# A change to a kernel

A Trainium2 kernel in Tile. Each change is traced through the code before it is run; then its result is given, and at the end why.

## The inputs

From the reference program:

~~~python
kernel_name = 'mk_seq_preln_d2_jaxref_r8_1abd85'
~~~

The reference program's inputs, by name, type and shape:

~~~text
L0_attn_z: float32 [2, 1024, 128]
L0_attn_wq: float32 [128, 64]
L0_attn_wk: float32 [128, 64]
L0_attn_wv: float32 [128, 64]
L0_attn_fcq_w: float32 [64, 1024]
L0_attn_fcq_b: float32 [1024]
L0_attn_fck_w: float32 [64, 1024]
L0_attn_fck_b: float32 [1024]
L0_attn_fcv_w: float32 [64, 1024]
L0_attn_fcv_b: float32 [1024]
L0_attn_fco_w: float32 [1024, 128]
L0_attn_fco_b: float32 [128]
L0_ffn_router_w: float32 [8, 128]
L0_ffn_up_proj: float32 [8, 128, 256]
L0_ffn_down_proj: float32 [8, 128, 128]
L1_attn_W_kv_down: float32 [128, 128]
L1_attn_W_k_up: float32 [128, 128]
L1_attn_W_v_up: float32 [128, 128]
L1_attn_W_q: float32 [128, 128]
L1_attn_W_q_rope: float32 [128, 32]
L1_attn_W_k_rope: float32 [128, 32]
L1_attn_W_o: float32 [128, 128]
L1_ffn_Wr1: float32 [128, 32]
L1_ffn_br1: float32 [32]
L1_ffn_Wr2: float32 [32, 8]
L1_ffn_br2: float32 [8]
L1_ffn_Ws1: float32 [128, 512]
L1_ffn_bs1: float32 [512]
L1_ffn_Ws2: float32 [512, 128]
L1_ffn_bs2: float32 [128]
L1_ffn_We1: float32 [8, 128, 512]
L1_ffn_be1: float32 [8, 512]
L1_ffn_We2: float32 [8, 512, 128]
L1_ffn_be2: float32 [8, 128]
~~~

## The kernel

This version passes the check below. Parts that the changes do not touch are left out, as marked.

~~~python
import math
from contextlib import ExitStack
import concourse.bass as bass
import concourse.tile as tile
from concourse import mybir
# ... lines 6 to 11 stand in the diff
ET = mybir.EngineType
P = 128
C = 128
NB = 2
T = 1024
NT = T // P
QB = 512
NQB = T // QB
TPB = QB // P
H0, D0 = 16, 64
# ... lines 22 to 27 stand in the diff
    return ap.to_broadcast(list(shape))
@with_exitstack
def two_layers(ctx, tc, a, out):
    nc = tc.nc
    const = ctx.enter_context(tc.tile_pool(name="const", bufs=1))
    psum = {}
    def enter_psum(stack, ns, nt, na):
        for k, bufs in (("s", ns), ("t", nt), ("a", na)):
            psum[k] = stack.enter_context(tc.tile_pool(name=f"ps{k}", bufs=bufs, space=bass.MemoryType.PSUM))
    small = ctx.enter_context(tc.tile_pool(name="small", bufs=4))
    def wide():
        return psum["s"].tile([P, 2 * QB], F32, tag="s", name="ps_s")
    def bank():
        return psum["t"].tile([P, QB], F32, tag="t", name="ps_t")
    def acc_bank():
# ... lines 43 to 49 stand in the diff
        xb = const.tile([P, NT, C], F32, tag=f"x{b}", name=f"x{b}")
        src = a["x"][b].rearrange("(t p) c -> p t c", p=P)
        for n in range(NQB):
            nc.sync.dma_start(out=xb[:, n * TPB:(n + 1) * TPB, :], in_=src[:, n * TPB:(n + 1) * TPB, :])
        xs.append(xb)
    ident = const.tile([P, P], F32, tag="ident", name="ident")
    make_identity(nc, ident)
    ones_row = const.tile([1, P], F32, tag="ones_row", name="ones_row")
# ... lines 58 to 66 stand in the diff
        for t in range(NT):
            nc.vector.bn_stats(stats[:, t, :], xb[:, t, :])
            nc.vector.bn_aggr(mv[:, t, :], stats[:, t, :])
            if t % 2 == 1:
                yield
        std = small.tile([P, NT], F32, tag="std", name="std", bufs=2)
# ... lines 73 to 79 stand in the diff
                yield
# ... lines 81 to 87 stand in the diff
            nc.scalar.copy(lnT[:, n * 2 * P:(n + 1) * 2 * P], ps[:, :2 * P])
    def layernorm_T(b, pool):
        got = []
# ... lines 91 to 109 stand in the diff
        def pick(values, tag):
            m, r = t2(f"r_m{tag}"), t2(f"r_k{tag}")
            eq, hot = t3("r_eq"), t3(f"r_h{tag}")
            nc.vector.tensor_reduce(m[:, :, 0], values, AX.X, ALU.max)
            nc.vector.tensor_tensor(eq, values, bc(m, shape), ALU.is_equal)
            nc.vector.tensor_tensor(eq, eq, rank3, ALU.mult)
            nc.vector.tensor_reduce(r[:, :, 0], eq, AX.X, ALU.max)
# ... lines 117 to 125 stand in the diff
            nc.scalar.activation(g2, den, AF.Exp, scale=0.5)
            nc.vector.tensor_scalar(den, g2, 1.0, None, ALU.add)
            nc.vector.reciprocal(g1, den)
            nc.vector.tensor_tensor(g2, g2, g1, ALU.mult)
        else:
            nc.vector.tensor_tensor(den, m1, m2, ALU.add)
# ... lines 132 to 137 stand in the diff
        gT = pool.tile([NE, T], F32, tag="gT", name="gT", bufs=2)
        for n in range(NQB):
            ps = bank()
            for q in range(TPB):
# ... lines 142 to 147 stand in the diff
            nc.tensor.transpose(ps[:, q * P:(q + 1) * P], oT[:, q * P:(q + 1) * P], ident)
        xv = xs[b][:, n * TPB:(n + 1) * TPB, :].rearrange("p t c -> p (t c)")
        nc.vector.tensor_tensor(xv, ps, xv, ALU.add)
    def run_skewed(steps, skew):
        waiting = []
        for first, second in steps:
            got = first()
            waiting.append((second, got))
            if len(waiting) > skew:
                f, g = waiting.pop(0)
                f(g)
        for f, g in waiting:
            f(g)
    with ExitStack() as st:
        enter_psum(st, 2, 3, 1)
        w0 = st.enter_context(tc.tile_pool(name="w0", bufs=1))
        a0 = st.enter_context(tc.tile_pool(name="a0", bufs=1))
        dr = st.enter_context(tc.tile_pool(name="dr0", bufs=2, space=bass.MemoryType.DRAM))
        NP = H0 // 2
        wqk = load(w0, "wqk", [C, 2 * D0], a["wqk"], nc.scalar)
        wv = load(w0, "wv", [C, D0], a["wv"], nc.scalar)
        fcqk = w0.tile([P, H0 * D0], F32, tag="fcqk", name="fcqk")
        for h, k in enumerate(("fcq", "fck")):
            nc.scalar.dma_start(out=fcqk[h * D0:(h + 1) * D0, :], in_=a[k][:D0, :])
        fcv = load(w0, "fcv", [D0, H0 * D0], a["fcv"][:D0, :], nc.scalar)
        bias = {}
        for k in "qkv":
            bias[k] = load(w0, f"b{k}", [P, NP], a[f"fc{k}"][D0:D0 + 1, :].rearrange("o (j p) -> p (o j)", p=P),
# ... lines 176 to 185 stand in the diff
            lnT = got[0]
            zqk = a0.tile([P, T], F32, tag="zqk", name="zqk", bufs=2)
            zv = a0.tile([P, NT, D0], F32, tag="zv", name="zv", bufs=2)
            lat[b] = zqk, zv
            for n in range(NQB):
                yield
                cols = slice(n * QB, (n + 1) * QB)
                ps = bank()
                nc.tensor.matmul(ps, wqk, lnT[:, cols], start=True, stop=True)
                nc.vector.tensor_copy(zqk[:, cols], ps)
            yield
            ps = bank()
            for t in range(NT):
                nc.tensor.matmul(ps[:, t * D0:(t + 1) * D0], lnT[:, t * P:(t + 1) * P], wv, start=True, stop=True)
            nc.scalar.copy(zv.rearrange("p t d -> p (t d)"), ps)
        def output_weights():
            fcvT = w0.tile([P, NP, D0], F32, tag="fcvT", name="fcvT")
            ps = bank()
            for j in range(NP):
                nc.tensor.transpose(ps[:, j * D0:(j + 1) * D0], fcv[:, j * P:(j + 1) * P], ident[:D0, :D0])
            nc.vector.tensor_copy(fcvT.rearrange("p j d -> p (j d)"), ps)
            for n in range(2):
                yield
                ps = bank()
                for q in range(NP // 2):
                    j = n * NP // 2 + q
                    for h in range(2):
                        rows = slice(h * D0, (h + 1) * D0)
# ... lines 214 to 216 left out
        def output_bias():
# ... lines 218 to 221 left out
            row = w0.tile([1, C], F32, tag="obrow", name="obrow")
# ... lines 223 to 229 left out
        def project_qk(b, pr, n):
# ... lines 231 to 234 left out
            z, cols = lat[b][0], slice(n * QB, (n + 1) * QB)
            got = []
            for h in range(2):
                ps = bank()
                rows = slice(h * D0, (h + 1) * D0)
# ... lines 240 to 245 left out
        N = len(units)
        probs, probsT, sums, recips, accs, aoTs = {}, {}, {}, {}, {}, {}
        def scores(i):
            b, pr, qt = units[i]
            qk = pairs[b, pr]
            s = [wide(), wide()]
            for n in range(2):
                for h in range(2):
                    rows = slice(h * D0, (h + 1) * D0)
# ... lines 255 to 261 left out
        def exponentials(i, s, nmx):
            b, pr, qt = units[i]
# ... lines 264 to 275 left out
        def scale(key, rs):
# ... lines 277 to 279 left out
            rows = small.tile([2 * NT, P], F32, tag="rsT0", name="rsT0", bufs=2)
            nc.scalar.copy(rows, ps[:2 * NT, :P])
            r = a0.tile([P, T], F32, tag="recip", name="recip", bufs=2)
            flat = dr.tile([2, T], F32, tag="flat", name="flat")
# ... lines 284 to 298 left out
        def values(i):
            b, pr, qt = units[i]
# ... lines 301 to 303 left out
            acc, zv = accs[key], lat[b][1]
            cols = slice(qt % TPB * P, (qt % TPB + 1) * P)
# ... lines 306 to 315 left out
        def project_out(b, t0, nt, js):
# ... lines 317 to 322 left out
            xv = xs[b][:, t0:t0 + nt, :].rearrange("p t c -> p (t c)")
            nc.vector.tensor_tensor(xv, ps[:, :nt * C], xv, ALU.add)
        with tc.manual_schedule(engines={ET.PE, ET.DVE, ET.Activation}):
# ... lines 326 to 332 left out
            for i in range(N + 3):
# ... lines 334 to 359 left out
                b, pr, qt = units[i]
# ... lines 361 to 378 left out
    w1 = ctx.enter_context(tc.tile_pool(name="w1", bufs=1))
    wkv = load(w1, "wkv", [C, C], a["w_kv_down"], nc.sync)
    wqk1 = {}
    for k in "qk":
        w = w1.tile([C, 3, 2, 64], F32, tag=f"w{k}1", name=f"w{k}1")
        for g in range(2):
            src = a[f"w{k}1"][g]
            nc.sync.dma_start(out=w[:, g, :, :32], in_=src[:, :64].rearrange("c (o d) -> c o d", o=2))
            for o in range(2):
                nc.sync.dma_start(out=w[:, g, o, 32:], in_=src[:, 64:96])
                nc.sync.dma_start(out=w[:, 2, o, g * 32:(g + 1) * 32], in_=src[:, 96:128])
        wqk1[k] = w
    wv1 = load(w1, "wv1", [C, H1 * D1], a["w_v_up"], nc.sync)
    wo1 = load(w1, "wo1", [H1 * D1, C], a["w_o"], nc.sync)
    cosT = w1.tile([P, T], F32, tag="cosT", name="cosT")
    sinT = w1.tile([P, T], F32, tag="sinT", name="sinT")
    hmask = w1.tile([P, 4], F32, tag="hmask", name="hmask")
    for o in range(2):
        rows, rot = slice(o * 64, o * 64 + 32), slice(o * 64 + 32, o * 64 + 64)
        nc.gpsimd.memset(cosT[rows, :], 1.0)
        nc.gpsimd.memset(sinT[rows, :], 0.0)
        nc.sync.dma_start(out=cosT[rot, :], in_=a["c_rope"][:32, :])
        nc.sync.dma_start(out=sinT[rot, :], in_=a["c_rope"][32:, :])
        nc.sync.dma_start(out=hmask[rows, :], in_=a["c_hmask"][:32, :4])
        nc.gpsimd.memset(hmask[rot, :], 1.0)
# ... lines 404 to 420 stand in the diff
            rps = bank()
            for t in range(NT):
                nc.tensor.matmul(rps[:, t * NE:(t + 1) * NE], lnT[:, t * P:(t + 1) * P], router0,
                                 start=True, stop=True)
            gT = top2(rps[:, :NT * NE].rearrange("p (t e) -> p t e", e=NE), f0, False)
            for n in range(NQB):
                cols = slice(n * QB, (n + 1) * QB)
                acc = acc_bank()
                def first(e):
                    s, gb = wide(), bank()
                    for i in range(2):
                        nc.tensor.matmul(s[:, i * QB:(i + 1) * QB], up0[:, e, i * P:(i + 1) * P],
                                         lnT[:, cols], start=True, stop=True)
                    nc.tensor.matmul(gb, sel[:, e, :], gT[:, cols], start=True, stop=True)
                    h = f0.tile([P, QB], F32, tag="h", name="h", bufs=4)
                    nc.scalar.activation(h, s[:, :QB], AF.Silu)
                    nc.vector.tensor_tensor(h, h, s[:, QB:], ALU.mult)
                    nc.vector.tensor_tensor(h, h, gb, ALU.mult)
                    return h
                def second(h, e):
                    nc.tensor.matmul(acc, down0[:, e, :], h, start=(e == 0), stop=(e == NE - 1))
                run_skewed([(lambda e=e: first(e), lambda h, e=e: second(h, e)) for e in range(NE)], 1)
                oT = f0.tile([C, QB], F32, tag="oT", name="oT", bufs=2)
                nc.scalar.copy(oT, acc)
                add_transposed(b, n, oT)
# ... lines 446 to 457 stand in the diff
            lnT = got[0]
            ckv = a1.tile([C, T], F32, tag="ckv", name="ckv")
            for n in range(NQB):
                yield
                cols = slice(n * QB, (n + 1) * QB)
                ps = bank()
# ... lines 464 to 471 stand in the diff
                for n in range(NQB):
                    yield
                    cols = slice(n * QB, (n + 1) * QB)
                    rot = a1.tile([P, QB], F32, tag="rot", name="rot", bufs=2)
                    for m, dst, table in ((2, rot, sinT), (0, o[0][:, cols], cosT), (1, o[1][:, cols], cosT)):
                        ps = bank()
                        nc.tensor.matmul(ps, w[:, m, :], src[:, cols], start=True, stop=True)
# ... lines 479 to 495 stand in the diff
        def short(i):
            return i < N and units[i][1] < TPB
        def scores(i):
            b, qt, pr = units[i]
            nk = (qt + 1) * P
            if short(i):
                both = wide()
                s = [both[:, h * QB:(h + 1) * QB] for h in range(2)]
            else:
                s = [wide(), wide()]
            for n in range((nk + QB - 1) // QB):
# ... lines 507 to 514 stand in the diff
            nmx = small.tile([P, 1], F32, tag="nmx", name="nmx", bufs=4)
            nc.vector.tensor_tensor_reduce(s[:, :nk], s[:, :nk], cmask[:, T - nk:], -1.0, 3e38,
                                           ALU.add, ALU.min, nmx)
            return nmx
        def exponentials(i, s, nmx):
            b, qt, pr = units[i]
            nk = (qt + 1) * P
            if pr == 0:
                sums[b, qt] = small.tile([P, H1], F32, tag="ssum1", name="ssum1", bufs=2)
            p = a1.tile([P, 2, T], F32, tag="p", name="p", bufs=2)
            probs[i] = p
            for h in range(2):
                head = pr // 4 * 8 + h * 4 + pr % 4
                nc.scalar.activation(p[:, h, :nk], s[h][:, :nk], AF.Exp, bias=nmx[h], scale=-1.0,
                                     accum_out=sums[b, qt][:, head:head + 1])
        def blocks(i):
            return [(h, j) for h in range(2) for j in range(units[i][1] + 1)]
        def fill(i, f):
            ps = bank()
            for c, (h, j) in enumerate(blocks(i)[4 * f:4 * f + 4]):
                nc.tensor.transpose(ps[:, c * P:(c + 1) * P], probs[i][:, h, j * P:(j + 1) * P], ident)
            return ps
        def evict(i, f, ps, copy):
            n = min(4, len(blocks(i)) - 4 * f)
            copy(probsT[i][:, 4 * f:4 * f + n, :], ps[:, :n * P].rearrange("p (j q) -> p j q", q=P))
        def reciprocals(key):
            rs = small.tile([P, H1], F32, tag="rs1", name="rs1", bufs=2)
            nc.vector.reciprocal(rs, sums.pop(key))
            full = small.tile([P, H1, D1], F32, tag="rsw1", name="rsw1", bufs=2)
            nc.vector.tensor_copy(full, bc(rs.unsqueeze(2), [P, H1, D1]))
            return full
        def spread(key, full):
            ps = bank()
            nc.tensor.matmul(ps[:, :P], full.rearrange("p h d -> p (h d)"), ident, start=True, stop=True)
            r = small.tile([P, P], F32, tag="recip1", name="recip1", bufs=2)
            nc.scalar.copy(r, ps[:, :P])
            recips[key] = r
        def values(i):
            b, qt, pr = units[i]
            if pr == 0:
                accs[b, qt] = acc_bank()
            acc = accs[b, qt]
# ... lines 557 to 563 stand in the diff
            if pr == 7:
                aoT = small.tile([H1 * D1, P], F32, tag="ao1", name="ao1", bufs=2)
                nc.vector.tensor_tensor(aoT, acc[:, :P], recips.pop((b, qt)), ALU.mult)
                outs[b, qt] = aoT
        def project_out(b, qt):
            ps = bank()
            nc.tensor.matmul(ps[:, :C], outs.pop((b, qt)), wo1, start=True, stop=True)
            xv = xs[b][:, qt, :]
            nc.vector.tensor_tensor(xv, ps[:, :C], xv, ALU.add)
# ... lines 573 to 582 stand in the diff
                issued[i] = s, [maximum(i, s[0]), maximum(i, s[1])]
            for i in range(N + 3):
                ends = units[i - 1][:2] if 1 <= i <= N and units[i - 1][2] == 7 else None
                ahead = short(i) and short(i + 1)
                if i < N and i not in issued:
                    if ahead:
                        issue(i)
                    else:
                        s = scores(i)
                if ahead:
                    issue(i + 1)
                ps = []
                if 1 <= i <= N:
                    nf = (len(blocks(i - 1)) + 3) // 4
                    probsT[i - 1] = a1.tile([P, 2 * NT, P], F32, tag="pT", name="pT", bufs=2)
                    for f in range(nf):
                        ps.append(fill(i - 1, f))
                        if f == 0 and not short(i - 1):
                            evict(i - 1, 0, ps[0], nc.scalar.copy)
                if i < N:
# ... lines 603 to 608 left out
                if ps:
                    del probs[i - 1]
                    if short(i - 1):
                        turn = nf == 1 and i % 2 == 0
                        evict(i - 1, 0, ps[0], nc.scalar.copy if turn else nc.vector.tensor_copy)
                        if nf > 1:
                            evict(i - 1, 1, ps[1], nc.scalar.copy)
                    else:
                        for f in range(1, nf):
                            evict(i - 1, f, ps[f], nc.scalar.copy if f == 3 else nc.vector.tensor_copy)
                if 2 <= i <= N + 1:
                    values(i - 2)
                    if units[i - 2] == (0, NT - 1, 7):
                        spread_values(1)
                if ends:
# ... lines 624 to 693 stand in the diff
        return np.asarray(v).reshape(1, -1)
    def rotary(w):
        w = np.asarray(w)
        return [w, w[:, DR // 2:], w[:, :DR // 2]]
    def heads_and_rotary(w, r):
        w = np.asarray(w)
        return np.stack([np.concatenate([w[:, g * 64:(g + 1) * 64], *rotary(r)], 1) for g in range(2)])
    a0 = {k: np.asarray(i[f"L0_attn_{k}"]) for k in
          ("z", "wq", "wk", "wv", "fcq_w", "fcq_b", "fck_w", "fck_b", "fcv_w", "fcv_b", "fco_w", "fco_b")}
    f1 = {k: np.asarray(i[f"L1_ffn_{k}"]) for k in
          ("Wr1", "br1", "Wr2", "br2", "Ws1", "bs1", "Ws2", "bs2", "We1", "be1", "We2", "be2")}
    a = {
        "x": a0["z"], "wqk": np.concatenate([a0["wq"], a0["wk"]], 1), "wv": a0["wv"],
        "fco_w": a0["fco_w"], "fco_b": row(a0["fco_b"]),
        "router_w": np.asarray(i["L0_ffn_router_w"]).T,
        "up_proj": i["L0_ffn_up_proj"], "down_proj": i["L0_ffn_down_proj"],
# ... lines 710 to 712 left out
        "wr1": f1["Wr1"], "br1": f1["br1"].reshape(-1, 1),
# ... lines 714 to 725 left out
    hmask = np.zeros((64 + DR, 8), f)
# ... lines 727 to 745 left out
~~~

## The check

Each version is built for the chip and then run in the instruction-level simulator with its race detector on. The run must end, and the outputs must be finite and agree with the reference within bounds. A version can fail by a data race, a semaphore race, a deadlock, NaN or inf, wrong values, a read of memory that it has not written, or a refusal by the build. The simulator fills memory that was never written with NaN and refuses most reads of bytes that still belong to an earlier tile. Tile gives a tile its slot at its first write; tiles of one tag take their slots in the order in which the code first writes them, while other ready work may be reordered; a deadlock over slots is found when the kernel is built.

## Change 1, to the kernel above

~~~diff
--- before.py
+++ after.py
@@ -6,6 +6,8 @@
 from concourse._compat import with_exitstack
 from concourse.masks import make_identity
 F32 = mybir.dt.float32
+I32 = mybir.dt.int32
+U32 = mybir.dt.uint32
 AF = mybir.ActivationFunctionType
 ALU = mybir.AluOpType
 AX = mybir.AxisListType
@@ -22,6 +24,7 @@
 H1, D1, DR = 16, 8, 32
 NE = 8
 NI = 4
+NS = (2 * T - NE) // P + NE
 EPS = 1e-5
 NEG = -1e30
 def bc(ap, shape):
@@ -43,7 +46,8 @@
         return psum["a"].tile([P, QB], F32, tag="a", name="ps_a")
     def load(pool, name, shape, src, eng):
         t = pool.tile(list(shape), F32, tag=name, name=name)
-        eng.dma_start(out=t, in_=src)
+        eng.dma_start(out=t if len(src.shape) == 2 else t.rearrange("p (a b) -> p a b", b=src.shape[-1])
+                      if len(shape) == 2 else t, in_=src)
         return t
     xs = []
     for b in range(NB):
@@ -58,9 +62,15 @@
     nc.vector.memset(ones_row, 1.0)
     eps_col = const.tile([P, 1], F32, tag="eps_col", name="eps_col")
     nc.vector.memset(eps_col, EPS)
-    sel = const.tile([NE, NE, P], F32, tag="sel", name="sel")
+    upper = load(const, "upper", [P, P], a["c_causal"], nc.scalar)
+    nc.vector.tensor_scalar(upper, upper, 0.0, None, ALU.is_lt)
+    ones = const.tile([P, P], F32, tag="ones", name="ones")
+    nc.vector.memset(ones, 1.0)
+    late0 = ctx.enter_context(ExitStack())
+    f0w = late0.enter_context(tc.tile_pool(name="f0w", bufs=1, side="right"))
+    sel = f0w.tile([NE, NE, P], F32, tag="sel", name="sel")
     nc.vector.tensor_copy(sel, bc(ident[:NE, :NE].unsqueeze(2), [NE, NE, P]))
-    def layernorm_steps(b, pool, got, bufs=2):
+    def layernorm_steps(b, pool, got, bufs=2, tag="lnT", keep=None):
         xb = xs[b]
         stats = small.tile([P, NT, 6], F32, tag="bnst", name="bnst", bufs=2)
         mv = small.tile([P, NT, 2], F32, tag="bnmv", name="bnmv", bufs=2)
@@ -73,7 +83,7 @@
         nc.scalar.activation(std, mv[:, :, 1], AF.Sqrt, bias=eps_col)
         rstd = small.tile([P, NT], F32, tag="rstd", name="rstd", bufs=2)
         nc.vector.reciprocal(rstd, std)
-        lnT = pool.tile([C, T], F32, tag="lnT", name="lnT", bufs=bufs)
+        lnT = pool.tile([C, T], F32, tag=tag, name=tag, bufs=bufs)
         got.append(lnT)
         for n in range(NT // 2):
             if n:
@@ -81,7 +91,7 @@
             ps = bank()
             for q in range(2):
                 t = n * 2 + q
-                y = small.tile([P, C], F32, tag="lny", name="lny", bufs=3)
+                y = keep[:, t, :] if keep is not None else small.tile([P, C], F32, tag="lny", name="lny", bufs=3)
                 nc.vector.tensor_scalar(y, xb[:, t, :], mv[:, t, 0:1], rstd[:, t:t + 1],
                                         ALU.subtract, ALU.mult)
                 nc.tensor.transpose(ps[:, q * P:(q + 1) * P], y, ident)
@@ -91,19 +101,18 @@
         for _ in layernorm_steps(b, pool, got):
             pass
         return got[0]
-    def top2(logits_ps, pool, softmax_of_top):
+    def picks(lg, softmax_of_top, got):
         shape = [P, NT, NE]
         def t3(tag):
             return small.tile(shape, F32, tag=tag, name=tag, bufs=1)
         def t2(tag):
             return small.tile([P, NT, 1], F32, tag=tag, name=tag, bufs=1)
-        lg = t3("r_lg")
-        nc.vector.tensor_copy(lg, logits_ps)
         mx, ssum, rs = t2("r_mx"), t2("r_sum"), t2("r_rs")
         nc.vector.tensor_reduce(mx[:, :, 0], lg, AX.X, ALU.max)
         nc.vector.tensor_tensor(lg, lg, bc(mx, shape), ALU.subtract)
         pr = t3("r_pr")
         nc.scalar.activation(pr, lg, AF.Exp)
+        yield
         nc.vector.tensor_reduce(ssum[:, :, 0], pr, AX.X, ALU.add)
         nc.vector.reciprocal(rs, ssum)
         nc.vector.tensor_tensor(pr, pr, bc(rs, shape), ALU.mult)
@@ -117,9 +126,11 @@
             nc.vector.tensor_tensor(hot, eq, bc(r, shape), ALU.is_equal)
             return m, hot
         m1, hot1 = pick(pr, "1")
+        yield
         rest = t3("r_rest")
         nc.vector.scalar_tensor_tensor(rest, hot1, -2.0, pr, ALU.mult, ALU.add)
         m2, hot2 = pick(rest, "2")
+        yield
         g1, g2, den = t2("r_g1"), t2("r_g2"), t2("r_den")
         if softmax_of_top:
             nc.vector.tensor_tensor(den, m2, m1, ALU.subtract)
@@ -132,6 +143,15 @@
             nc.vector.reciprocal(den, den)
             nc.vector.tensor_tensor(g1, m1, den, ALU.mult)
             nc.vector.tensor_tensor(g2, m2, den, ALU.mult)
+        got += [hot1, hot2, g1, g2]
+    def top2(logits_ps, pool, softmax_of_top):
+        got = []
+        lg = small.tile([P, NT, NE], F32, tag="r_lg", name="r_lg", bufs=1)
+        nc.vector.tensor_copy(lg, logits_ps)
+        for _ in picks(lg, softmax_of_top, got):
+            pass
+        hot1, hot2, g1, g2 = got
+        shape = [P, NT, NE]
         nc.vector.tensor_tensor(hot1, hot1, bc(g1, shape), ALU.mult)
         nc.vector.tensor_tensor(hot2, hot2, bc(g2, shape), ALU.mult)
         nc.vector.tensor_tensor(hot1, hot1, hot2, ALU.add)
@@ -142,6 +162,49 @@
                 nc.tensor.transpose(ps[:NE, q * P:(q + 1) * P], hot1[:, n * TPB + q, :], ident)
             nc.vector.tensor_copy(gT[:, n * QB:(n + 1) * QB], ps[:NE, :])
         return gT
+    def places(hot1, hot2, got):
+        shape = [P, NT, NE]
+        hot = small.tile(shape, F32, tag="s_hot", name="s_hot", bufs=1)
+        nc.vector.tensor_tensor(hot, hot1, hot2, ALU.add)
+        flat = hot.rearrange("p t e -> p (t e)")
+        n = NT * NE
+        ps = bank()
+        nc.tensor.matmul(ps[:, :n], upper, flat, start=True, stop=False)
+        for d in range(1, NT):
+            nc.tensor.matmul(ps[:, d * NE:n], ones, flat[:, :n - d * NE], start=False, stop=(d == NT - 1))
+        total = bank()
+        nc.tensor.matmul(total[:, :n], ones, flat, start=True, stop=True)
+        yield
+        count = small.tile([P, NE, 1], F32, tag="s_cnt", name="s_cnt", bufs=1)
+        nc.vector.tensor_reduce(count[:, :, 0], total[:, :n].rearrange("p (t e) -> p e t", e=NE), AX.X, ALU.add)
+        pos = small.tile(shape, F32, tag="s_pos", name="s_pos", bufs=1)
+        nc.vector.tensor_copy(pos, ps[:, :n].rearrange("p (t e) -> p t e", e=NE))
+        square = [P, NE, NE]
+        wide_e = small.tile(square, F32, tag="s_sq", name="s_sq", bufs=1)
+        tiles = small.tile([P, NE], F32, tag="s_tl", name="s_tl", bufs=1)
+        upto = small.tile([P, 1, NE], F32, tag="s_up", name="s_up", bufs=1)
+        nc.vector.tensor_tensor(wide_e, bc(count, square), bc(steps128.unsqueeze(1), square), ALU.is_gt)
+        nc.vector.tensor_reduce(tiles, wide_e, AX.X, ALU.add)
+        nc.vector.tensor_tensor(wide_e, bc(tiles.unsqueeze(1), square), before, ALU.mult)
+        nc.vector.tensor_reduce(upto[:, 0, :], wide_e, AX.X, ALU.add)
+        yield
+        base = small.tile([P, 1, NE], F32, tag="s_bs", name="s_bs", bufs=1)
+        nc.vector.tensor_tensor(base[:, 0, :], upto[:, 0, :], tiles, ALU.subtract)
+        nc.vector.scalar_tensor_tensor(pos, bc(base, shape), float(P), pos, ALU.mult, ALU.add)
+        rows = small.tile([P, 2, NT], F32, tag="s_rw", name="s_rw", bufs=1)
+        for k, h in enumerate((hot1, hot2)):
+            nc.vector.tensor_tensor(hot, h, pos, ALU.mult)
+            nc.vector.tensor_reduce(rows[:, k, :], hot, AX.X, ALU.add)
+        row = small.tile([P, 2, NT], U32, tag="s_ru", name="s_ru", bufs=2)
+        nc.vector.tensor_copy(row, rows)
+        yield
+        ge = small.tile([1, NS, NE], F32, tag="s_ge", name="s_ge", bufs=1)
+        ef = small.tile([1, NS], F32, tag="s_ef", name="s_ef", bufs=1)
+        ei = small.tile([1, NS], I32, tag="s_ei", name="s_ei", bufs=2)
+        nc.vector.tensor_tensor(ge, bc(nth.unsqueeze(2), [1, NS, NE]), bc(upto[:1], [1, NS, NE]), ALU.is_ge)
+        nc.vector.tensor_reduce(ef, ge, AX.X, ALU.add)
+        nc.vector.tensor_scalar(ei, ef, float(NE - 1), None, ALU.min)
+        got += [row, ei]
     def add_transposed(b, n, oT):
         ps = bank()
         for q in range(TPB):
@@ -176,10 +239,16 @@
                            nc.sync)
         fco = load(w0, "fco", [P, NP, C], a["fco_w"].rearrange("(j p) c -> p j c", p=P), nc.scalar)
         fco_b = load(w0, "fco_b", [1, C], a["fco_b"], nc.scalar)
+        steps128 = const.tile([P, NE], F32, tag="steps128", name="steps128")
+        before = const.tile([P, NE, NE], F32, tag="before", name="before")
+        nth = const.tile([1, NS], F32, tag="nth", name="nth")
         router0 = load(const, "router0", [C, NE], a["router_w"], nc.gpsimd)
         rank3 = load(const, "rank3", [P, NT, NE], a["c_rank"], nc.gpsimd)
-        up0 = load(const, "up0", [C, NE, 2 * P], a["up_proj"].rearrange("e c d -> c e d"), nc.gpsimd)
-        down0 = load(const, "down0", [P, NE, C], a["down_proj"].rearrange("e d c -> d e c"), nc.gpsimd)
+        nc.vector.tensor_scalar(steps128, rank3[:, 0, :], -float(P), float(P * NE), ALU.mult, ALU.add)
+        nc.vector.tensor_tensor(before, bc(rank3[:, :1, :], [P, NE, NE]), rank3.rearrange("p e r -> p r e"), ALU.is_ge)
+        nc.gpsimd.iota(nth, [[1, NS]], base=0, channel_multiplier=0, allow_small_or_imprecise_dtypes=True)
+        up0 = load(f0w, "up0", [C, NE, 2 * P], a["up_proj"].rearrange("e c d -> c e d"), nc.gpsimd)
+        down0 = load(f0w, "down0", [P, NE, C], a["down_proj"].rearrange("e d c -> d e c"), nc.gpsimd)
         def latents(b):
             got = []
             yield from layernorm_steps(b, a0, got)
@@ -404,17 +473,6 @@
     cmask = w1.tile([P, T], F32, tag="cmask", name="cmask")
     nc.gpsimd.memset(cmask[:, :T - P], 0.0)
     nc.sync.dma_start(out=cmask[:, T - P:], in_=a["c_causal"])
-    wr1 = load(w1, "wr1", [C, 32], a["wr1"], nc.gpsimd)
-    br1 = load(w1, "br1", [32, 1], a["br1"], nc.gpsimd)
-    wr2 = load(w1, "wr2", [33, NE], a["wr2"], nc.gpsimd)
-    bs1 = load(w1, "bs1", [P, NI], a["bs1"], nc.gpsimd)
-    be1 = load(w1, "be1", [P, NE, NI], a["be1"], nc.gpsimd)
-    bs2 = load(w1, "bs2", [C, 1], a["bs2"], nc.gpsimd)
-    be2 = load(w1, "be2", [NE, C], a["be2"], nc.gpsimd)
-    ws1 = load(w1, "ws1", [C, NI * P], a["ws1"], nc.gpsimd)
-    ws2 = load(w1, "ws2", [P, NI, C], a["ws2"].rearrange("(i p) c -> p i c", p=P), nc.gpsimd)
-    we1 = load(w1, "we1", [C, NE, NI * P], a["we1"].rearrange("e c d -> c e d"), nc.gpsimd)
-    we2 = load(w1, "we2", [P, NE * NI, C], a["we2"].rearrange("e (i p) c -> p (e i) c", p=P), nc.gpsimd)
     with tc.tile_pool(name="f0", bufs=1) as f0:
         for b in range(NB):
             lnT = layernorm_T(b, f0)
@@ -446,12 +504,163 @@
     for k in "sta":
         psum.pop(k)
     late.close()
+    late0.close()
+    enter_psum(ctx, 2, 3, 1)
+    w2 = ctx.enter_context(tc.tile_pool(name="w2", bufs=1, side="right"))
+    wr1 = load(w2, "wr1", [C, 32], a["wr1"], nc.gpsimd)
+    br1 = load(w2, "br1", [32, 1], a["br1"], nc.gpsimd)
+    wr2 = load(w2, "wr2", [33, NE], a["wr2"], nc.gpsimd)
+    bs1 = load(w2, "bs1", [P, NI], a["bs1"], nc.gpsimd)
+    be1 = load(w2, "be1", [P, NE * NI], a["be1"].rearrange("p e i -> p (e i)"), nc.gpsimd)
+    be2 = load(w2, "be2", [P, NE * C], bc(a["be2"].rearrange("(o e) c -> o (e c)", o=1), [P, NE * C]), nc.gpsimd)
+    bs2 = load(w2, "bs2", [P, C], bc(a["bs2"].rearrange("c o -> o c"), [P, C]), nc.gpsimd)
+    ws1 = load(w2, "ws1", [C, NI * P], a["ws1"], nc.gpsimd)
+    ws2 = load(w2, "ws2", [P, NI, C], a["ws2"].rearrange("(i p) c -> p i c", p=P), nc.gpsimd)
+    we1 = load(w2, "we1", [C, NE * NI * P], a["we1"].rearrange("e c d -> c e d"), nc.gpsimd)
+    we2 = load(w2, "we2", [P, NE * NI * C], a["we2"].rearrange("e (i p) c -> p (e i) c", p=P), nc.gpsimd)
+    f1 = ctx.enter_context(tc.tile_pool(name="f1", bufs=1, side="right"))
+    dr1 = ctx.enter_context(tc.tile_pool(name="dr1", bufs=1, space=bass.MemoryType.DRAM))
+    slots, results = [], []
+    for b in range(NB):
+        slots.append(dr1.tile([NS * P, C], F32, tag="slots", name="slots", bufs=NB))
+        results.append(dr1.tile([NS * P, C], F32, tag="results", name="results", bufs=NB))
+        flat = slots[b].rearrange("(p r) c -> p (r c)", p=P)
+        for c0 in range(0, NS * C, T - P):
+            w = min(T - P, NS * C - c0)
+            nc.sync.dma_start(out=flat[:, c0:c0 + w], in_=cmask[:, :w])
+    norms, gains, rows_of, tiles_of = {}, {}, {}, {}
+    def route1(b, pool):
+        got = []
+        y = pool.tile([P, NT, C], F32, tag="y", name="y", bufs=1)
+        yield from layernorm_steps(b, pool, got, 1, "lnT1", y)
+        norms[b] = lnT = got[0]
+        nc.gpsimd.tensor_tensor(xs[b], xs[b], bc(bs2.unsqueeze(1), [P, NT, C]), ALU.add)
+        logits = small.tile([P, NT, NE], F32, tag="r_lg", name="r_lg", bufs=1)
+        for n in range(NQB):
+            yield
+            r1 = f1.tile([33, QB], F32, tag="r1", name="r1", bufs=1)
+            nc.gpsimd.memset(r1[32:33, :], 1.0)
+            cols = slice(n * QB, (n + 1) * QB)
+            ps = bank()
+            nc.tensor.matmul(ps[:32, :], wr1, lnT[:, cols], start=True, stop=True)
+            nc.vector.tensor_scalar(r1[:32, :], ps[:32, :], br1, 0.0, ALU.add, ALU.max)
+            yield
+            rps = bank()
+            for q in range(TPB):
+                nc.tensor.matmul(rps[:, q * NE:(q + 1) * NE], r1[:, q * P:(q + 1) * P], wr2,
+                                 start=True, stop=True)
+            nc.vector.tensor_copy(logits[:, n * TPB:(n + 1) * TPB, :],
+                                  rps[:, :TPB * NE].rearrange("p (t e) -> p t e", e=NE))
+        got = []
+        yield from picks(logits, True, got)
+        hot1, hot2, g1, g2 = got
+        gains[b] = g = small.tile([P, 2, NT], F32, tag="s_g", name="s_g", bufs=NB)
+        for k, gk in enumerate((g1, g2)):
+            nc.vector.tensor_copy(g[:, k, :], gk[:, :, 0])
+        yield
+        got = []
+        yield from places(hot1, hot2, got)
+        rows_of[b], tiles_of[b] = row, _ = got
+        for t in range(NT):
+            for k in range(2):
+                nc.gpsimd.indirect_dma_start(
+                    out=slots[b], out_offset=bass.IndirectOffsetOnAxis(ap=row[:, k, t:t + 1], axis=0),
+                    in_=y[:, t, :], in_offset=None)
+    def experts1(b):
+        _, vals = nc.values_load_multi_w_load_instructions(
+            tiles_of[b], engines={ET.PE, ET.DVE, ET.Activation}, min_val=0, max_val=NE - 1,
+            skip_runtime_bounds_check_because="a count that is limited to NE - 1")
+        got, xT, h, hT = [], {}, {}, {}
+        for s0 in range(0, NS, TPB):
+            n = min(TPB, NS - s0)
+            back = f1.tile([P, TPB, C], F32, tag="back", name="back", bufs=2)
+            nc.sync.dma_start(out=back[:, :n, :],
+                              in_=slots[b][s0 * P:(s0 + n) * P, :].rearrange("(t p) c -> p t c", p=P))
+            got.append(back)
+        def turn(s0):
+            n = min(TPB, NS - s0)
+            ps = bank()
+            for q in range(n):
+                nc.tensor.transpose(ps[:, q * P:(q + 1) * P], got[s0 // TPB][:, q, :], ident)
+            xT[s0] = f1.tile([C, TPB * P], F32, tag="xT1", name="xT1", bufs=2)
+            nc.scalar.copy(xT[s0][:, :n * P], ps[:, :n * P])
+        yield
+        turn(0)
+        for i in range(NS + 2):
+            yield
+            if i < NS:
+                ps = bank()
+                nc.tensor.matmul(ps, xT[i // TPB * TPB][:, i % TPB * P:(i % TPB + 1) * P],
+                                 we1[:, bass.ds(vals[i] * (NI * P), NI * P)], start=True, stop=True)
+                h[i] = f1.tile([P, NI * P], F32, tag="h1", name="h1", bufs=2)
+                nc.vector.tensor_copy(h[i], ps)
+                if i % TPB == TPB - 1 and i + 1 < NS:
+                    turn(i + 1)
+            if 1 <= i <= NS:
+                ps = bank()
+                for f in range(NI):
+                    nc.tensor.transpose(ps[:, f * P:(f + 1) * P], h[i - 1][:, f * P:(f + 1) * P], ident)
+                hT[i - 1] = f1.tile([P, NI * P], F32, tag="hT1", name="hT1", bufs=2)
+                for f in range(NI):
+                    nc.scalar.activation(hT[i - 1][:, f * P:(f + 1) * P], ps[:, f * P:(f + 1) * P], AF.Silu,
+                                         bias=be1[:, bass.ds(vals[i - 1] * NI + f, 1)])
+            if i >= 2:
+                ps = bank()
+                for f in range(NI):
+                    nc.tensor.matmul(ps[:, :C], hT[i - 2][:, f * P:(f + 1) * P],
+                                     we2[:, bass.ds((vals[i - 2] * NI + f) * C, C)],
+                                     start=(f == 0), stop=(f == NI - 1))
+                o = f1.tile([P, C], F32, tag="o1", name="o1", bufs=3)
+                nc.vector.tensor_tensor(o, ps[:, :C], be2[:, bass.ds(vals[i - 2] * C, C)],
+                                        ALU.add)
+                nc.sync.dma_start(out=results[b][(i - 2) * P:(i - 1) * P, :], in_=o)
+    def combine1(b):
+        z = []
+        for t in range(NT):
+            z.append([f1.tile([P, C], F32, tag="z", name="z", bufs=8) for _ in range(2)])
+            for k in range(2):
+                nc.gpsimd.indirect_dma_start(
+                    out=z[t][k], out_offset=None, in_=results[b],
+                    in_offset=bass.IndirectOffsetOnAxis(ap=rows_of[b][:, k, t:t + 1], axis=0))
+        for t in range(NT):
+            if t % 2 == 0:
+                yield
+            xv = xs[b][:, t, :]
+            for k in range(2):
+                nc.vector.scalar_tensor_tensor(xv, z[t][k], gains[b][:, k, t:t + 1], xv, ALU.mult, ALU.add)
+            if t % TPB == TPB - 1:
+                n = t // TPB
+                nc.sync.dma_start(
+                    out=out[b, n * QB:(n + 1) * QB, :].rearrange("(t p) c -> p t c", p=P),
+                    in_=xs[b][:, n * TPB:(n + 1) * TPB, :])
+    def shared1(b, pool):
+        hs = {}
+        for n in range(NQB):
+            cols = slice(n * QB, (n + 1) * QB)
+            for i2 in range(NI // 2):
+                s = wide()
+                for i in (0, 1):
+                    f = 2 * i2 + i
+                    nc.tensor.matmul(s[:, i * QB:(i + 1) * QB], ws1[:, f * P:(f + 1) * P], norms[b][:, cols],
+                                     start=True, stop=True)
+                hs[i2] = pool.tile([P, 2, QB], F32, tag="hs", name="hs", bufs=4)
+                for i in (0, 1):
+                    f = 2 * i2 + i
+                    nc.scalar.activation(hs[i2][:, i, :], s[:, i * QB:(i + 1) * QB], AF.Silu, bias=bs1[:, f:f + 1])
+                yield
+            ps = bank()
+            for q in range(TPB):
+                for f in range(NI):
+                    nc.tensor.matmul(ps[:, q * C:(q + 1) * C], hs[f // 2][:, f % 2, q * P:(q + 1) * P], ws2[:, f, :],
+                                     start=(f == 0), stop=(f == NI - 1))
+            xv = xs[b][:, n * TPB:(n + 1) * TPB, :].rearrange("p t c -> p (t c)")
+            nc.vector.tensor_tensor(xv, ps, xv, ALU.add)
+            yield
     with ExitStack() as st:
-        enter_psum(st, 2, 3, 1)
         a1 = st.enter_context(tc.tile_pool(name="a1", bufs=1))
-        vx = a1.tile([P, NT, 4, 160], F32, tag="vx", name="vx")
+        vx = a1.tile([P, NT, 4, 104], F32, tag="vx", name="vx")
         nc.gpsimd.memset(vx, 0.0)
-        qTs, kTs, ckvs, kms = {}, {}, {}, {}
+        qTs, kTs, ckvs, qms = {}, {}, {}, {}
         def prepare(b):
             got = []
             yield from layernorm_steps(b, a1, got, 1)
@@ -464,8 +673,8 @@
                 nc.tensor.matmul(ps, wkv, lnT[:, cols], start=True, stop=True)
                 nc.scalar.copy(ckv[:, cols], ps)
             ckvs[b] = ckv
-            for k, src, scale, keep, bufs in (("k", ckv, 1.0, kTs, 1),
-                                              ("q", lnT, 1.0 / math.sqrt(D1 + DR), qTs, 2)):
+            for k, src, scale, keep, bufs in (("k", ckv, 1.0, kTs, 2),
+                                              ("q", lnT, 1.0 / math.sqrt(D1 + DR), qTs, 1)):
                 w = wqk1[k].rearrange("c m o d -> c m (o d)")
                 o = [a1.tile([P, T], F32, tag=f"{k}{g}", name=f"{k}{g}", bufs=bufs) for g in range(2)]
                 keep[b] = o
@@ -479,17 +688,23 @@
                         nc.vector.scalar_tensor_tensor(dst, ps, scale, table[:, cols], ALU.mult, ALU.mult)
                     for g in range(2):
                         nc.gpsimd.tensor_tensor(o[g][:, cols], o[g][:, cols], rot, ALU.add)
-        def mask_keys(b, pr):
-            km = a1.tile([P, T], F32, tag="km", name="km", bufs=8)
-            nc.gpsimd.tensor_scalar(km, kTs[b][pr // 4], hmask[:, pr % 4:pr % 4 + 1], 1.0, ALU.mult, ALU.mult)
-            kms[b, pr] = km
+        def mask_queries(b, qt):
+            qm = a1.tile([P, 8, P], F32, tag="qm", name="qm", bufs=2)
+            for g in range(2):
+                nc.gpsimd.tensor_tensor(qm[:, g * 4:(g + 1) * 4, :],
+                                        bc(qTs[b][g][:, qt * P:(qt + 1) * P].unsqueeze(1), [P, 4, P]),
+                                        bc(hmask.unsqueeze(2), [P, 4, P]), ALU.mult)
+            qms[b, qt] = qm
         def spread_values(b):
-            for t in range(NT):
+            for n in range(NQB):
                 ps = bank()
-                nc.tensor.matmul(ps[:, :H1 * D1], ckvs[b][:, t * P:(t + 1) * P], wv1, start=True, stop=True)
-                nc.vector.tensor_copy(
-                    vx[:, t].rearrange("p g (h x) -> p g h x", x=40)[:, :, :, :D1],
-                    ps[:, :H1 * D1].rearrange("p (g h d) -> p g h d", g=4, d=D1))
+                for q in range(TPB):
+                    t = n * TPB + q
+                    nc.tensor.matmul(ps[:, q * P:(q + 1) * P], ckvs[b][:, t * P:(t + 1) * P], wv1,
+                                     start=True, stop=True)
+                for h in range(4):
+                    nc.vector.tensor_copy(vx[:, n * TPB:(n + 1) * TPB, :, h * 32:h * 32 + D1],
+                                          ps.rearrange("p (t g h d) -> p t g h d", t=TPB, g=4, d=D1)[:, :, :, h, :])
         units = [(b, qt, pr) for b in range(NB) for qt in range(NT) for pr in range(8)]
         N = len(units)
         probs, probsT, sums, recips, accs, outs = {}, {}, {}, {}, {}, {}
@@ -507,8 +722,8 @@
                 w = min(QB, nk - n * QB)
                 for h in range(2):
                     rows = slice(h * 64, h * 64 + 64)
-                    nc.tensor.matmul(s[h][:, n * QB:n * QB + w], qTs[b][pr // 4][rows, qt * P:(qt + 1) * P],
-                                     kms[b, pr][rows, n * QB:n * QB + w], start=True, stop=True)
+                    nc.tensor.matmul(s[h][:, n * QB:n * QB + w], qms[b, qt][rows, pr, :],
+                                     kTs[b][pr // 4][rows, n * QB:n * QB + w], start=True, stop=True)
             return s
         def maximum(i, s):
             nk = (units[i][1] + 1) * P
@@ -557,7 +772,7 @@
             for j in range(qt + 1):
                 for h in range(2):
                     g = pr // 4 * 2 + h
-                    nc.tensor.matmul(acc[g * 32:(g + 1) * 32, :P], vx[:, j, g, pr % 4 * 32:(pr % 4 + 1) * 32],
+                    nc.tensor.matmul(acc[g * 32:(g + 1) * 32, :P], vx[:, j, g, pr % 4 * 24:pr % 4 * 24 + 32],
                                      probsT[i][:, h * (qt + 1) + j, :],
                                      start=(pr % 4 == 0 and j == 0), stop=(pr % 4 == 3 and j == qt))
             del probsT[i]
@@ -573,10 +788,10 @@
         with tc.manual_schedule(engines={ET.PE, ET.DVE, ET.Activation, ET.Pool}):
             for _ in prepare(0):
                 pass
-            for pr in range(8):
-                mask_keys(0, pr)
+            mask_queries(0, 0)
             spread_values(0)
             steps = prepare(1)
+            routing, experts = route1(0, f1), experts1(0)
             issued = {}
             def issue(i):
                 s = scores(i)
@@ -624,70 +839,39 @@
                     spread(ends, full)
                 if i >= 3 and units[i - 3][2] == 7:
                     project_out(*units[i - 3][:2])
+                if N // 2 + 3 <= i < N // 2 + 32:
+                    next(routing, None)
+                elif i >= N // 2 + 34:
+                    next(experts, None)
                 if i < N:
                     b, qt, pr = units[i]
                     if b == 0 and qt >= 3 and i % 2:
                         next(steps, None)
-                    if b == 0 and qt == NT - 1:
-                        if pr == 0:
-                            for _ in steps:
-                                pass
-                        mask_keys(1, pr)
-    late2 = ctx.enter_context(ExitStack())
-    enter_psum(late2, 2, 2, 2)
-    with tc.tile_pool(name="f1", bufs=1) as f1:
-        for b in range(NB):
-            lnT = layernorm_T(b, f1)
-            r1 = f1.tile([33, T], F32, tag="r1", name="r1", bufs=2)
-            nc.gpsimd.memset(r1[32:33, :], 1.0)
-            for n in range(NQB):
-                cols = slice(n * QB, (n + 1) * QB)
-                ps = bank()
-                nc.tensor.matmul(ps[:32, :], wr1, lnT[:, cols], start=True, stop=True)
-                nc.vector.tensor_scalar(r1[:32, cols], ps[:32, :], br1, 0.0, ALU.add, ALU.max)
-            rps = bank()
-            for t in range(NT):
-                nc.tensor.matmul(rps[:, t * NE:(t + 1) * NE], r1[:, t * P:(t + 1) * P], wr2,
-                                 start=True, stop=True)
-            gT = top2(rps[:, :NT * NE].rearrange("p (t e) -> p t e", e=NE), f1, True)
-            for n in range(NQB):
-                cols = slice(n * QB, (n + 1) * QB)
-                acc = acc_bank()
-                nc.tensor.matmul(acc, be2, gT[:, cols], start=True, stop=False)
-                gates = {}
-                def first(e, i2):
-                    w, bias = (ws1, bs1) if e == NE else (we1[:, e], be1[:, e])
-                    s = wide()
-                    for i in (0, 1):
-                        f = 2 * i2 + i
-                        nc.tensor.matmul(s[:, i * QB:(i + 1) * QB], w[:, f * P:(f + 1) * P], lnT[:, cols],
-                                         start=True, stop=True)
-                    if e < NE and i2 == 0:
-                        ps = bank()
-                        nc.tensor.matmul(ps, sel[:, e, :], gT[:, cols], start=True, stop=True)
-                        gates[e] = f1.tile([P, QB], F32, tag="gb", name="gb", bufs=2)
-                        nc.vector.tensor_copy(gates[e], ps)
-                    h = f1.tile([P, 2, QB], F32, tag="h1", name="h1", bufs=4)
-                    for i in (0, 1):
-                        f = 2 * i2 + i
-                        nc.scalar.activation(h[:, i, :], s[:, i * QB:(i + 1) * QB], AF.Silu,
-                                             bias=bias[:, f:f + 1])
-                        if e < NE:
-                            nc.vector.tensor_tensor(h[:, i, :], h[:, i, :], gates[e], ALU.mult)
-                    return h
-                def second(h, e, i2):
-                    for i in (0, 1):
-                        f = 2 * i2 + i
-                        w = ws2[:, f, :] if e == NE else we2[:, e * NI + f, :]
-                        nc.tensor.matmul(acc, w, h[:, i, :], start=False, stop=(e == NE - 1 and f == NI - 1))
-                run_skewed([(lambda e=e, i2=i2: first(e, i2), lambda h, e=e, i2=i2: second(h, e, i2))
-                            for e in (NE, *range(NE)) for i2 in range(NI // 2)], 1)
-                oT = f1.tile([C, QB], F32, tag="oT1", name="oT1", bufs=2)
-                nc.vector.tensor_scalar(oT, acc, bs2, None, ALU.add)
-                add_transposed(b, n, oT)
-                nc.sync.dma_start(
-                    out=out[b, n * QB:(n + 1) * QB, :].rearrange("(t p) c -> p t c", p=P),
-                    in_=xs[b][:, n * TPB:(n + 1) * TPB, :])
+                    if (b, qt, pr) == (0, NT - 1, 4):
+                        for _ in steps:
+                            pass
+                    if pr == 5 and (b, qt) != (NB - 1, NT - 1):
+                        mask_queries(*((b, qt + 1) if qt + 1 < NT else (b + 1, 0)))
+    with tc.tile_pool(name="f2", bufs=1) as f2, tc.manual_schedule(engines={ET.PE, ET.DVE, ET.Activation, ET.Pool}):
+        def run(*steps):
+            for g in steps:
+                next(g, None)
+        routing, first, second = route1(1, f2), shared1(0, f2), shared1(1, f2)
+        run(routing)
+        for _ in range(7):
+            run(experts, routing, first)
+        run(routing, routing, routing)
+        for _ in range(7):
+            run(second, routing)
+        for _ in range(8):
+            run(routing)
+        last, before_last = experts1(1), combine1(0)
+        for _ in range(6):
+            run(before_last, last)
+        for _ in last:
+            pass
+        for _ in combine1(1):
+            pass
 def _arrays(i):
     import numpy as np
     def row(v):
~~~

### Trace

1. Hunks in diff order.
- Adds I32 and U32, and NS = (2048-8)//128 + 8 = 23.
- `load` gets a 3-D form.
- `upper`, `ones` and a right-side pool `f0w` are added; `sel`, `up0` and `down0` move into it.
- `layernorm_steps` gains `tag` and `keep`.
- `top2` is split into `picks`, and `places` computes slot rows.
- `steps128`, `before` and `nth` constants are added.
- The layer-1 FFN weights move to `w2`, with pools `f1` and `dr1`.
- `route1`, `experts1`, `combine1` and `shared1` are added.
- `vx` shrinks from 160 to 104 columns.
- Tag bufs: `k0/k1` go from 1 to 2, `q0/q1` from 2 to 1.
- `mask_keys` becomes `mask_queries` (`qm`, bufs 2).
- `spread_values` packs four tiles per bank.
- `values` uses a step of 24.
- The main loop interleaves routing and experts, and the dense FFN tail is replaced.

2. `load` and `f0w`. For `we1` the shape has 2 entries and the source 3, so the tile is viewed as `p (a b)` with b=512. `up0` keeps its 3-D tile. `sel` is written from `ident` before the layer-0 FFN, and `late0.close()` follows that FFN. The names have their writers.

3. Constants. `before` and `steps128` read `rank3`, loaded just above them. `nth` comes from a gpsimd iota into [1,23]. Each has a writer before `places` reads it.

4. `places`. One group accumulates into `ps[:, :64]`: `upper` starts it, then d=1..7 add at columns d*8:64, with `stop` at d=7. The start matmul covers all 64 columns, so every later one adds where the bit is set. `total` is in another bank. With counts summing to 2048, the tiles sum to at most 23, which NS holds.

5. `vx` at 104 columns. Values of head k lie at 32k:32k+8, and the window is 24k:24k+32. For k=0 the window is 0:32 and head 1 starts at 32. For k=3 it is 72:104; head 2 ends at 72 and head 3 is at 96:104, offset 24. Each head lands at offset 8k with zeros elsewhere, and the memset of `vx` supplies the zeros. The layout is right.

6. `mask_queries` values. `qm[:, g*4+j, :]` is the query of group g times `hmask[:, j]`, and `scores` takes `qms[b, qt][rows, pr, :]` with `kTs[b][pr // 4]`. The mask on either factor gives the same product. Both operands are SBUF, which Pool may read.

7. Space and PSUM. PSUM: 2 wide tiles of two banks, 3 and 1 make 8 banks. SBUF roughly: `a1` 89 KiB, `w2` 42, `f1` 32, `w1` 17, `const` 11, `small` about 10, near 201 KiB against about 208 usable. No overflow shows.

8. Lifetime of `q0/q1`, now with one slot. Does batch 1's query tile get its first write before batch 0's last read? The writers sit in `prepare(1)`, advanced by `if b == 0 and qt >= 3 and i % 2: next(steps, None)`. The yields need counting:
- `layernorm_steps`: `if t % 2 == 1: yield` gives 4. In `for n in range(NT // 2)`, `if n: yield` gives 3. Total 7; the printed lines between them hold no other yield.
- `ckv` loop: 2, total 9.
- k loop: yields 10 and 11.
- q loop: yields 12 and 13.
The q body for n=0 stands after yield 12, so it runs on the 13th `next`; n=1 runs on the 14th.

9. When those calls happen. For b=0, i = 8*qt + pr. Calls 1-4 are at i=25,27,29,31; calls 5-8 at 33..39; calls 9-12 at 41..47; call 13 at i=49, which is (0,6,1); call 14 at i=51, (0,6,3). At i=49 `nc.vector.scalar_tensor_tensor(dst, ps, scale, table[:, cols], ...)` makes the first write of batch 1's `q0`, then of `q1`. Then Pool gets `nc.gpsimd.tensor_tensor(o[g][:, cols], o[g][:, cols], rot, ALU.add)`.

10. When batch 0's tile is last read. `if pr == 5 and (b, qt) != ...: mask_queries(b, qt + 1)`. The last for batch 0 is at (0,6,5), i=53, reading `qTs[0][g][:, 896:1024]` for query tile 7. That is four trips after the first write of batch 1's tile. The exhaustion of `steps` at (0,7,4) looks like a guard, but it only sets a latest point; the generator already ended at i=51.

11. Can anything reorder this? The block is `tc.manual_schedule(engines={ET.PE, ET.DVE, ET.Activation, ET.Pool})`, so DVE and Pool keep the written order. DVE's write at i=49 needs the only `q0` slot, freed after every accessor of the old tile, among them Pool's multiply at i=53. Before that multiply Pool has the add of i=49, which reads DVE's result. The cycle is: DVE write of new `q0` -> release of old `q0` -> Pool mask at i=53 -> Pool add at i=49 -> DVE write. Could the slot be handed over early, giving a stale read? The release depends on all accessors, so the outcome is a cycle, not a race.

12. Did the removed code avoid this? With `q` at 2 bufs, batch 1 took the other slot. The old k tile at 1 buf had its batch-0 readers, `mask_keys(0, pr)`, all before the loop. The swap to k=2 is needed, since `scores` now reads `kTs[0]` to the end of batch 0; the cut of q to 1 is what breaks the order.

13. Remaining places, briefly. `shared1(0, f2)` reads `norms[0]` from `f1`, and `route1(1, f2)` writes `lnT1` in `f2`, so no slot is shared. The six `back` loads use 2 slots in written order; the third waits for `turn(0)`'s transposes, which do not depend on it. `z` uses 8 slots for 16 tiles, in order of use. Indirect scatter rows are unique per token and expert, so no index repeats. The register-held slices stay within range since `ei` is limited to 7.

14. Weighing. The `q0/q1` cycle holds on every schedule and is found when slots are assigned at build, before any data moves. Nothing else found comes earlier. The forecast is a deadlock over the single `q` slot in the layer-1 attention loop.

Verdict before the run: it deadlocks (chance of passing: 4 in 100).

### Result

The version deadlocked.

~~~text
DeadlockException: Deadlock detected!
Tile q0_10575 (needed by I-10686, InstTensorScalarPtr from kernel.py::688) is waiting for a slot of tag 'q0' (without tag= or offset=, a tile's tag is its name) of pool 'a1' (bufs=1); all of that tag's slots are held by q0_8948.
Tile ps_t_10710 (needed by I-10711, InstMatmult from kernel.py::750) is waiting for a slot of tag 't' of pool 'pst' (bufs=3); all of that tag's slots are held by ps_t_10684, ps_t_10687, ps_t_10705.
If the tiles on a line above must be live at the same time, raise bufs= for their tag or give some of them another tag.
  line 926, in kernel: with tile.TileContext(nc) as tc:
~~~

## Trying a fix

Steps 8 to 11 found it: `q0_10575` is batch 1's query tile, waiting for `q0_8948`; `ps_t_10710` starves behind it. The q stage must start after i=53. Gating `steps` at qt 4 supplies that without the extra 8 KiB of a second slot.

~~~diff
--- before.py
+++ after.py
@@ -846,5 +846,5 @@
                 if i < N:
                     b, qt, pr = units[i]
-                    if b == 0 and qt >= 3 and i % 2:
+                    if b == 0 and qt >= 4 and i % 2:
                         next(steps, None)
                     if (b, qt, pr) == (0, NT - 1, 4):
~~~

Call k now falls at i=31+2k, so the q bodies run at i=57 and i=59, after Pool's last read of batch 0's queries at i=53. The generator ends before `mask_queries(1, 0)` at i=61, and `spread_values(1)` at i=65 still finds `ckvs[1]`. SBUF is unchanged. The deadlock stopped the build, so a fault in the runtime-offset experts or the indirect DMAs could still be hidden; nothing printed shows one. Chance of passing: 86 in 100.

The patched version passed the check.

The run confirms that starting `steps` at qt 4 removes the deadlock and that no hidden fault fails the check; the patched version was not run on a chip. The patch cures the fault. It gives up the four calls at i=25 to 31, so batch 1's preparation overlaps later trips. A second `q` slot is another place, but by step 7's rough total its 8 KiB may not fit.

## Why change 1 failed

The rule is Tile's slot rule, which the check states in part: a tile takes its slot at its first write. As step 11 says, the slot comes free only after every accessor of the old tile. That last accessor must therefore not wait, through its engine's order or through data, on the first write of the new tile. It may stand later in the code if nothing ties it to that write, as with the `z` tiles: all 16 gathers of `combine1` are written before the first read of a `z` tile, on 8 slots. Here Pool keeps the written order, so its multiply at i=53 stands behind its add of i=49, which reads what DVE writes into the new tile.

The passing kernel had two `q` slots, and its masked keys for batch 0 were made before the loop.

On a chip. The build stops while the instructions are being ordered, so no program exists and nothing reaches a chip.

The trace in hindsight. The forecast was right. Steps 8 to 11 decided it, and the recount gives their numbers.

Step 11 rested on `tc.manual_schedule` keeping DVE and Pool in written order; the message agrees with it. The result settles the doubt about an early handover of the slot: Tile waits and reports the cycle.

Step 13 named no second fault, and the patched version showed none. The space total of step 7 is confirmed only so far as the patched version, whose tiles are the same, passes.

To carry over. When a change cuts a tag's bufs or moves a read of an old tile later, find where the tile that needs its slot is first written, counting yields if a generator places it, and compare that with the old tile's last read. If the read comes later, follow what it waits for, through data, through slots and through the kept order of its engine: it is a deadlock when that leads back to the new write.
